# Moving row-maximum matmuls between two PSUM banks in the first attention layer, and starting the second layer's probability sum with a copy

A Trainium2 kernel in raw Bass, reviewed for correctness before it was run.

## The reference

~~~python
import numpy as np
import jax
import jax.numpy as jnp
def _softmax(x, axis=-1):
    return jax.nn.softmax(x, axis=axis)
def _gelu(x):
    return jax.nn.gelu(x, approximate=True)
def _silu(x):
    return jax.nn.silu(x)
def _sigmoid(x):
    return jax.nn.sigmoid(x)
def _layernorm(x, axis=-1, eps=1e-5):
    m = jnp.mean(x, axis=axis, keepdims=True)
    v = jnp.var(x, axis=axis, keepdims=True)
    return (x - m) / jnp.sqrt(v + eps)
def _scatter_add(tgt, idx, src, axis=0):
    return tgt.at[idx].add(src)
def _segment_sum(src, seg, n):
    return jax.ops.segment_sum(src, seg, n)
kernel_name = 'mk_conv_seq_d2_conv_nchw256_95fe4f'
def setup_inputs(seed: int = 0):
    np.random.seed(seed)
    _w = jnp.asarray
    def _rec_inputs():
        import jax
        import jax.numpy as jnp
        _gk = jax.random.key(seed)
        x = -0.0002928 + 1 * jax.random.normal(jax.random.fold_in(_gk, 1), (4, 256, 64, 64), jnp.float32)
        return x
    x = _rec_inputs()
    def _L0_conv_setup():
        import jax, jax.numpy as jnp
        import numpy as np
        B, C, H, W = (4, 256, 64, 64)
        CQK = C // 8
        key = jax.random.key(seed)
        ks = jax.random.split(key, 4)
        scale = 0.02
        x = jax.random.normal(ks[0], (B, C, H, W), dtype=jnp.float32)
        Wq = jax.random.normal(ks[1], (CQK, C), dtype=jnp.float32) * scale
        bq = jnp.zeros((CQK,), dtype=jnp.float32)
        Wk = jax.random.normal(ks[2], (CQK, C), dtype=jnp.float32) * scale
        bk = jnp.zeros((CQK,), dtype=jnp.float32)
        Wv = jax.random.normal(ks[3], (C, C), dtype=jnp.float32) * scale
        bv = jnp.zeros((C,), dtype=jnp.float32)
        gamma = jnp.ones((1,), dtype=jnp.float32)
        return {'x': x, 'Wq': Wq, 'bq': bq, 'Wk': Wk, 'bk': bk, 'Wv': Wv, 'bv': bv, 'gamma': gamma}
    _L0_conv_all = _L0_conv_setup()
    _L0_conv_in = {k: v for k, v in _L0_conv_all.items() if k in ('Wq', 'bq', 'Wk', 'bk', 'Wv', 'bv', 'gamma', )}
    del _L0_conv_all
    def _L1_conv_setup():
        import jax, jax.numpy as jnp
        import numpy as np
        B, C, H, W = (8, 256, 64, 64)
        def conv1x1(x, w, b):
            return jnp.einsum('oc,nchw->nohw', w, x) + b[None, :, None, None]
        def maxpool2(x):
            return jax.lax.reduce_window(x, -jnp.inf, jax.lax.max, (1, 1, 2, 2), (1, 1, 2, 2), 'VALID')
        key = jax.random.key(seed)
        ks = jax.random.split(key, 10)
        d = C // 8
        dv = C // 2
        s = 0.05
        return {'x': jax.random.normal(ks[0], (B, C, H, W), jnp.float32), 'theta_w': jax.random.normal(ks[1], (d, C), jnp.float32) * s, 'theta_b': jax.random.normal(ks[2], (d,), jnp.float32) * s, 'phi_w': jax.random.normal(ks[3], (d, C), jnp.float32) * s, 'phi_b': jax.random.normal(ks[4], (d,), jnp.float32) * s, 'g_w': jax.random.normal(ks[5], (dv, C), jnp.float32) * s, 'g_b': jax.random.normal(ks[6], (dv,), jnp.float32) * s, 'out_w': jax.random.normal(ks[7], (C, dv), jnp.float32) * s, 'out_b': jax.random.normal(ks[8], (C,), jnp.float32) * s, 'gamma': jnp.array([0.3], jnp.float32)}
    _L1_conv_all = _L1_conv_setup()
    _L1_conv_in = {k: v for k, v in _L1_conv_all.items() if k in ('theta_w', 'theta_b', 'phi_w', 'phi_b', 'g_w', 'g_b', 'out_w', 'out_b', 'gamma', )}
    del _L1_conv_all
    return {
        "x": x,
        "L0_conv_Wq": _L0_conv_in["Wq"],
        "L0_conv_bq": _L0_conv_in["bq"],
        "L0_conv_Wk": _L0_conv_in["Wk"],
        "L0_conv_bk": _L0_conv_in["bk"],
        "L0_conv_Wv": _L0_conv_in["Wv"],
        "L0_conv_bv": _L0_conv_in["bv"],
        "L0_conv_gamma": _L0_conv_in["gamma"],
        "L1_conv_theta_w": _L1_conv_in["theta_w"],
        "L1_conv_theta_b": _L1_conv_in["theta_b"],
        "L1_conv_phi_w": _L1_conv_in["phi_w"],
        "L1_conv_phi_b": _L1_conv_in["phi_b"],
        "L1_conv_g_w": _L1_conv_in["g_w"],
        "L1_conv_g_b": _L1_conv_in["g_b"],
        "L1_conv_out_w": _L1_conv_in["out_w"],
        "L1_conv_out_b": _L1_conv_in["out_b"],
        "L1_conv_gamma": _L1_conv_in["gamma"],
    }
def reference(x, L0_conv_Wq, L0_conv_bq, L0_conv_Wk, L0_conv_bk, L0_conv_Wv, L0_conv_bv, L0_conv_gamma, L1_conv_theta_w, L1_conv_theta_b, L1_conv_phi_w, L1_conv_phi_b, L1_conv_g_w, L1_conv_g_b, L1_conv_out_w, L1_conv_out_b, L1_conv_gamma):
    import jax
    import jax.numpy as jnp
    def _L0_conv_ref(x, Wq, bq, Wk, bk, Wv, bv, gamma):
        import jax, jax.numpy as jnp
        import numpy as np
        B, C, H, W = (4, 256, 64, 64)
        CQK = C // 8
        b, c, h, w = x.shape
        n = h * w
        xf = x.reshape(b, c, n)
        q = jnp.einsum('oc,bcn->bon', Wq, xf) + bq[:, None]
        k = jnp.einsum('oc,bcn->bon', Wk, xf) + bk[:, None]
        v = jnp.einsum('oc,bcn->bon', Wv, xf) + bv[:, None]
        scores = jnp.einsum('bci,bcj->bij', q, k)
        attn = jax.nn.softmax(scores, axis=1)
        out = gamma * jnp.einsum('bcn,bnm->bcm', v, attn) + xf
        return out.reshape(b, c, h, w)
    def _L1_conv_ref(x, theta_w, theta_b, phi_w, phi_b, g_w, g_b, out_w, out_b, gamma):
        import jax, jax.numpy as jnp
        import numpy as np
        B, C, H, W = (8, 256, 64, 64)
        def conv1x1(x, w, b):
            return jnp.einsum('oc,nchw->nohw', w, x) + b[None, :, None, None]
        def maxpool2(x):
            return jax.lax.reduce_window(x, -jnp.inf, jax.lax.max, (1, 1, 2, 2), (1, 1, 2, 2), 'VALID')
        n, c, h, w = x.shape
        N, M = (h * w, h // 2 * (w // 2))
        theta = conv1x1(x, theta_w, theta_b).reshape(n, c // 8, N).transpose(0, 2, 1)
        phi = maxpool2(conv1x1(x, phi_w, phi_b)).reshape(n, c // 8, M)
        energy = jnp.einsum('nid,ndj->nij', theta, phi)
        attention = jax.nn.softmax(energy, axis=-1)
        g = maxpool2(conv1x1(x, g_w, g_b)).reshape(n, c // 2, M)
        out = jnp.einsum('ncj,nij->nci', g, attention)
        out = out.reshape(n, c // 2, h, w)
        out = conv1x1(out, out_w, out_b)
        return gamma * out + x
    def _gn(v, G=32, eps=1e-5):
        B_, C_, H_, W_ = v.shape
        g = v.reshape(B_, G, C_ // G, H_, W_)
        m = jnp.mean(g, axis=(2, 3, 4), keepdims=True)
        s = jnp.var(g, axis=(2, 3, 4), keepdims=True)
        return ((g - m) / jnp.sqrt(s + eps)).reshape(v.shape)
    def _ln_c(v, eps=1e-6):
        m = jnp.mean(v, axis=1, keepdims=True)
        s = jnp.var(v, axis=1, keepdims=True)
        return (v - m) / jnp.sqrt(s + eps)
    def _ln_t(v, eps=1e-5):
        m = jnp.mean(v, axis=-1, keepdims=True)
        s = jnp.var(v, axis=-1, keepdims=True)
        return (v - m) / jnp.sqrt(s + eps)
    def _to_tokens(v):
        B_, C_, H_, W_ = v.shape
        return v.reshape(B_, C_, H_ * W_).transpose(0, 2, 1)
    def _from_tokens(t, like):
        B_, C_, H_, W_ = like.shape
        return t.transpose(0, 2, 1).reshape(B_, C_, H_, W_)
    x = _L0_conv_ref(x, L0_conv_Wq, L0_conv_bq, L0_conv_Wk, L0_conv_bk, L0_conv_Wv, L0_conv_bv, L0_conv_gamma)
    x = _L1_conv_ref(x, L1_conv_theta_w, L1_conv_theta_b, L1_conv_phi_w, L1_conv_phi_b, L1_conv_g_w, L1_conv_g_b, L1_conv_out_w, L1_conv_out_b, L1_conv_gamma)
    return x
_drawn_inputs = setup_inputs
def setup_inputs(seed=0):
    import zlib
    import numpy as np
    out = dict(_drawn_inputs(seed))
    spreads = {'L0_conv_bq': (0.0, 0.8), 'L0_conv_bk': (0.0, 0.8), 'L0_conv_bv': (0.0, 0.1)}
    factors = {'L0_conv_Wq': 4.597,
     'L0_conv_Wk': 4.713,
     'L0_conv_Wv': 4.238,
     'L1_conv_theta_b': 8.0,
     'L1_conv_phi_b': 8.0,
     'L1_conv_g_b': 6.535,
     'L1_conv_out_b': 3.998}
    for name, (base, spread) in spreads.items():
        noise = np.random.default_rng([zlib.crc32(name.encode()), seed]).standard_normal(out[name].shape)
        drawn = base * np.exp(spread * noise) if base else spread * noise
        out[name] = jnp.asarray(drawn.astype(out[name].dtype))
    for name, factor in factors.items():
        out[name] = (out[name] * factor).astype(out[name].dtype)
    return out
~~~

## The kernel before

This version passed the check below.

Parts that the change does not touch are left out, as marked.

~~~python
from collections import namedtuple
from contextlib import ExitStack
import concourse.bass as bass
from concourse import mybir
B, C, N = 4, 256, 4096
P = 128
DK = C // 8
DV = C // 2
CT = C // P
R3 = 3 * DK
CH = 512
NCH = N // CH
SUBS = CH // P
IMG_W = 64
PW = IMG_W // 2
KT = (N // P, N // 4 // P)
KC = (N // CH, N // 4 // CH)
VT = (CT, 1)
WCOLS = 2 * P + C + DV
W_KQ, W_V, W_G = (0, P), 2 * P, 2 * P + C
COL_KQ, COL_BV, COL_BG, COL_BO, COL_G0, COL_G1 = (0, 1), 2, 4, 5, 7, 8
NCOLS = 9
PHASE = NCH * KT[0], NCH * KT[1]
IMAGE = sum(PHASE)
TILES = B * IMAGE
RING = 4
SRING = 3
AHEAD, SPLIT_AHEAD, SUM_AHEAD = 3, 2, 2
QSLOTS = 12
ASLOTS, PSLOTS = 4, 2
X0, X1, Y, S0, S1, S2, O0, A = range(8)
Job = namedtuple("Job", "name l b c k")
Entry = namedtuple("Entry", "place job")
# ... lines 34 to 39 left out
    return l, b, n, t
def chunk_no(l, b, n):
    return (2 * b + l) * NCH + n
def chunk_before(l, b, n):
    k = chunk_no(l, b, n) - 1
    return (k // NCH % 2, k // (2 * NCH), k % NCH) if k >= 0 else None
def wide(l, b, n):
    return l == 0 and n < NCH - 1
def gated(l, b):
    return l == 1 or b == 0
def begin_step(h, ahead):
    l, b, _, _ = tile_at(h)
    return max(h - ahead, tile_no(l, b, 0) if gated(l, b) else 0)
def begun_at(g, ahead):
    return [h for h in range(g, min(g + ahead + 1, TILES)) if begin_step(h, ahead) == g]
def make_plan():
    before, during, bank = {}, {}, {}
    def on(job, at):
        bank[job] = at
        return job
    def maxima(l, b, n, kc, sub, at):
        return on(Job("ST", l, b, n, kc * SUBS + sub), at)
    def project0(b, c, banks):
        k, v0, v1 = banks
        return (on(Job("K0", 0, b, c, 0), k), Job("K0L", 0, b, c, 0),
                on(Job("V0", 0, b, c, 0), v0), Job("V0L", 0, b, c, 0),
                on(Job("V0", 0, b, c, 1), v1), Job("V0L", 0, b, c, 1))
    def rounding(l, b, c):
        return [Job("X", l, b, c, 0)] + [Job("XL", l, b, c, k) for k in range(CT)]
    def put(g, place, *jobs):
        for job in jobs:
            during.setdefault(g, []).append(Entry(place, job))
    turn = [X1, Y, S0, S1, S2]
    st_turn = [X0, O0, A]
    begin = [*rounding(0, 0, 0), *rounding(0, 0, 1)]
    for c in range(NCH):
        k, kl, v0, vl0, v1, vl1 = project0(0, c, [turn[(3 * c + i) % len(turn)] for i in range(3)])
        st = [maxima(0, 0, 0, c - 1, s, st_turn[(4 * c + s) % 3]) for s in range(SUBS)] if c else []
        begin += st[:2] + [k, v0, kl] + st[2:] + [vl0, v1, vl1]
        if c + 2 < NCH:
            begin += rounding(0, 0, c + 2)
    begin += [maxima(0, 0, 0, NCH - 1, s, (X0, O0, A, X1)[s]) for s in range(SUBS)]
    begin.append(on(Job("M", 0, 0, 0, 0), X0))
    before[0] = begin
    for b in range(B):
        more = b + 1 < B
        for n in range(NCH):
            g = tile_no(0, b, n)
            prev = chunk_before(0, b, n)
            if prev is not None:
                if wide(*prev):
                    for k in range(SUBS):
                        put(g + 1 + k, 1, Job("R", *prev, k))
                    put(g + 1 + SUBS, 1, Job("D2", *prev, 0))
                else:
                    put(g, 1, on(Job("D2", *prev, 0), X1))
                if prev[0] == 0:
                    c, h = prev[2], g + 1 + SUBS
                    put(h + 1, 1, Job("N", *prev, 0))
                    put(h + 3, 1, Job("N", *prev, 1))
                    put(h + 5, 1, Job("X", 1, b, c, 0))
                    put(h + 6, 1, Job("XL", 1, b, c, 0))
                    put(h + 8, 1, Job("XL", 1, b, c, 1))
                    put(h + 10, 1, on(Job("K1", 1, b, c, 0), X1))
                    put(h + 11, 1, Job("K1K", 1, b, c, 0), Job("K1Q", 1, b, c, 0))
                    put(h + 12, 1, Job("K1M", 1, b, c, 0), Job("K1L", 1, b, c, 0))
                    put(h + 13, 3, on(Job("G1", 1, b, c, 0), X1))
                    put(h + 15, 1, on(Job("T1", 1, b, c, 0), X1))
                    put(h + 16, 1, Job("T1L", 1, b, c, 0))
                else:
                    for k in range(CT):
                        put(g + 3 + 2 * k, 1, on(Job("Z", *prev, k), X1))
                        put(g + 3 + 1 + 2 * k, 1, Job("ZA", *prev, k))
            put(g + 22, 1, Job("XB", 0, b, n, 0))
            if n + 1 < NCH:
                steps = sorted([(t, 3 if t else 1, X0) for t in range(26) if t not in (3, 6)]
                               + [(t, 1, X1) for t in (8, 11, 14, 18 if n else 17, 22, 23, 24, 25)], key=lambda e: e[:2])
                for i, (t, place, at) in enumerate(steps):
                    put(g + t, place, maxima(0, b, n + 1, i // SUBS, i % SUBS, at))
                put(g + 27, 1, Job("M", 0, b, n + 1, 0))
            else:
                for i, (t, place, at) in enumerate([(t, 3, X0) for t in range(28)]):
                    put(g + t, place, maxima(1, b, i // SUBS, 0, i % SUBS, at))
                if more:
                    for c in range(2):
                        put(g + 20 + 5 * c, 1, Job("X", 0, b + 1, c, 0))
                        put(g + 21 + 5 * c, 1, Job("XL", 0, b + 1, c, 0))
                        put(g + 23 + 5 * c, 1, Job("XL", 0, b + 1, c, 1))
            if wide(0, b, n):
                put(g + KT[0] - SUM_AHEAD, 3, Job("PL", 0, b, n, 0))
            if wide(0, b, n):
                put(g + KT[0], 1, on(Job("D1", 0, b, n, 0), X1))
            else:
                put(g + KT[0] - 1, 2, on(Job("D1", 0, b, n, 0), X1))
        last, c = (0, b, NCH - 1), NCH - 1
        d2 = on(Job("D2", *last, 0), X0)
        k1, g1 = on(Job("K1", 1, b, c, 0), X0), on(Job("G1", 1, b, c, 0), S0)
        t1 = on(Job("T1", 1, b, c, 0), S0)
        st = [maxima(1, b, 0, 1, s, (X1, Y, S1, S2)[s]) for s in range(SUBS)]
        m0 = on(Job("M", 1, b, 0, 0), X1)
        add = [Job("N", *last, k) for k in range(CT)]
        rnd = rounding(1, b, c)
        k1k, k1q, k1m, k1l = (Job(name, 1, b, c, 0) for name in ("K1K", "K1Q", "K1M", "K1L"))
        t1l = Job("T1L", 1, b, c, 0)
        if more:
            k0, k0l, v00, v00l, v01, v01l = project0(b + 1, 0, (S1, Y, S0))
            k1_, k1_l, v10, v10l, v11, v11l = project0(b + 1, 1, (S2, X1, S1))
            k2, k2l, v20, v20l, v21, v21l = project0(b + 1, 2, (O0, Y, X1))
            before[tile_no(1, b, 0)] = [
                d2, k0, v00, *add, v01, *rnd, k0l, v00l, v01l, k1_, v10, k1_l, v10l, v11, v11l,
                k1, *rounding(0, b + 1, 2), k1k, g1, k1m, t1, *rounding(0, b + 1, 3), *st, k2, v20, m0,
                k1q, k1l, t1l, k2l, v20l]
        else:
            before[tile_no(1, b, 0)] = [d2, *add, *rnd, k1, k1k, g1, k1m, t1, *st, m0, k1q, k1l, t1l]
        for n in range(NCH):
            g = tile_no(1, b, n)
            if n:
                prev = (1, b, n - 1)
                put(g, 1, on(Job("D2", *prev, 0), X0))
                for k in range(CT):
                    put(g + 2 + 2 * k, 3, on(Job("Z", *prev, k), X0))
                    put(g + 2 + 1 + 2 * k, 3, Job("ZA", *prev, k))
                if n + 1 < NCH:
                    put(g, 1, Job("M", 1, b, n + 1, 0))
                if n in (4, 5):
                    for i in range(2):
                        put(g + 5 + i, 1, maxima(1, b, NCH - 1, 0, 2 * (n - 4) + i, X1))
            else:
                for s in range(SUBS):
                    put(g + s, 3, maxima(1, b, 1, 1, s, X0))
                put(g + 5, 1, Job("M", 1, b, 1, 0))
            put(g + KT[1] - 1, 2, on(Job("D1", 1, b, n, 0), X0))
            if n + 2 < NCH:
                for s, (t, place) in enumerate(((4, 3), (5, 3), (6, 3), (7, 3))):
                    put(g + t, place, maxima(1, b, n + 2, 1, s, Y))
            if more:
                if n < NCH - 1:
                    for s, (t, place, at) in enumerate(((2, 3, Y), (3, 3, Y), (5, 3, X0), (6, 3, X0))):
                        put(g + t, place, maxima(0, b + 1, 0, n, s, at))
                if n == NCH - 2:
                    for s in range(SUBS):
                        put(g + 4 + s, 3, maxima(0, b + 1, 0, NCH - 1, s, Y))
                if n == NCH - 1:
                    put(g, 1, Job("M", 0, b + 1, 0, 0))
        if more:
            g = tile_no(1, b, 0)
            put(g, 1, v21)
            put(g + 1, 1, v21l)
            k_at = {3: 2, 4: 8 + 3, 5: 16 + 4, 6: 32 + 1, 7: 40 + 1}
            v_at = {3: (5, 8), 4: (8 + 6, 16 + 1), 5: (24, 24 + 3),
                    6: (PHASE[1] + 8, PHASE[1] + 11), 7: (PHASE[1] + 14, PHASE[1] + 17)}
            for c in range(3, NCH):
                k, kl, v0, vl0, v1, vl1 = project0(b + 1, c, (X1, X1, X1))
                put(g + k_at[c], 3, k)
                put(g + k_at[c] + 2, 1, kl)
# ... lines 195 to 202 left out
    tail = (1, B - 1, NCH - 1)
    end = [on(Job("D2", *tail, 0), X0)]
    end += [on(Job("Z", *tail, k), (X0, X1)[k]) for k in range(CT)] + [Job("ZA", *tail, k) for k in range(CT)]
    for entries in during.values():
        entries.sort(key=lambda e: e.place)
    return before, during, end, bank
BEFORE, DURING, END, BANK = make_plan()
# ... lines 210 to 217 left out
USE, USES = {}, [0] * 8
ROUND, HIGH = {}, {}
LAST_READ = []
ROW_OF = {}
for _job in job_order():
# ... lines 223 to 225 left out
    if _job.name == "X":
        ROUND[_job] = len(ROUND)
        LAST_READ.append(Job("G1", 1, _job.b, _job.c, 0) if _job.l else Job("V0", 0, _job.b, _job.c, 1))
    if _job.name in ("M", "D2") and _job not in BANK and not (_job.name == "D2" and wide(*_job[1:4])):
        ROW_OF[_job] = sum(j.name == _job.name for j in ROW_OF)
    if _job.name in ("K0", "V0", "K1Q", "K1K", "T1"):
        HIGH[_job] = len(HIGH)
LAST_MAX, LAST_ON_Y, LAST_ON = {}, {}, {}
# ... lines 234 to 238 left out
for _g, _jobs in BEFORE.items():
    for _job in _jobs:
        if _job in BANK and BANK[_job] >= S0:
            LAST_ON[_g, BANK[_job]] = _job
def build(nc, x_d, w_d, wo_d, cols_d, y_d):
    f32, f32r = mybir.dt.float32, mybir.dt.float32r
    ALU, ACT, AX = mybir.AluOpType, mybir.ActivationFunctionType, mybir.AxisListType
# ... lines 246 to 248 left out
    spill_v = nc.dram_tensor("spill", [B, C, N], f32, kind="Internal").ap().rearrange("b (t p) n -> p (b t) n", p=P)
    ctx = ExitStack()
    with ctx:
        def sb(name, shape, dt=f32):
            return ctx.enter_context(nc.sbuf_tensor(name, shape, dt))
        def pb(name):
            return ctx.enter_context(nc.psum_tensor(name, [P, CH], f32))
        def sem(name):
            return ctx.enter_context(nc.semaphore(name))
# ... lines 258 to 262 left out
        vl = (sb("vl0", [P, KT[0], C], f32r), sb("vl1", [P, KT[1], DV], f32r))
        prob = sb("prob", [P, RING, CH])
        prob_h = sb("prob_h", [P, RING, CH], f32r)
        prob_l = sb("prob_l", [P, RING, CH], f32r)
        xh = [sb(f"xh{i}", [P, CT, CH], f32r) for i in range(2)]
        xl = [sb(f"xl{i}", [P, CT, CH], f32r) for i in range(2)]
        w_sb = prob[:, :, :].rearrange("p i c -> p (i c)")[:, 0:CT * WCOLS].rearrange("p (t m) -> p t m", t=CT)
        wh = sb("wh", [P, CT, WCOLS], f32r)
        wl = sb("wl", [P, CT, WCOLS], f32r)
# ... lines 272 to 290 left out
        o_ps = [pb(f"o_ps{i}") for i in range(2)]
        acc = pb("acc")
        aux = (pb("aux0"), pb("aux1"), o_ps[1], *s_ps, o_ps[0], acc)
        w_in, cols_in = sem("w_in"), sem("cols_in")
        xa_in = [sem(f"xa_in{i}") for i in range(ASLOTS)]
# ... lines 296 to 299 left out
        s_full, p_ready, ph_ready, pl_ready = sem("s_full"), sem("p_ready"), sem("ph_ready"), sem("pl_ready")
        av_done, acc_done = sem("av_done"), sem("acc_done")
        full = [sem(f"full{i}") for i in range(len(aux))]
        free = [sem(f"free{i}") for i in range(len(aux))]
# ... lines 304 to 334 left out
        KQ_K, KQ_Q, NM = slice(0, 2 * DK), slice(2 * DK, R3), slice(R3, R3 + 2)
        Q_PAD = slice(2 * DK, P)
# ... lines 337 to 339 left out
        def _(sp):
# ... lines 341 to 364 left out
            def entry(job):
                name, l, b, c, k = job
                row = chunk_no(l, b, c)
                if name in ("N", "ZA") and k == CT - 1:
                    store_a(l, b, c)
                elif name == "XL" and l == 1 and k == CT - 1:
                    reload(0, b, c)
                elif name == "M" and job in ROW_OF:
                    i = ROW_OF[job]
                    sp.wait_ge(nm_turn, i + 1)
# ... lines 375 to 380 left out
            with nc.allow_non_contiguous_dma(reason="rows of one value per partition"):
                for g in range(TILES):
# ... lines 383 to 386 left out
                    for e in DURING.get(g, ()):
                        entry(e.job)
                        if e.job.name == "ZA" and e.job.k == CT - 1:
                            late.setdefault(g + 2, []).append(e.job)
                for job in END:
# ... lines 392 to 395 left out
        def _(pool):
# ... lines 397 to 404 left out
            def split_prob(h):
                i = h % RING
                pool.wait_ge(ph_ready, h + 1)
                wait(pool, av_done, h - RING + 1)
                nc.gpsimd.tensor_tensor(out=prob_l[:, i, :], in0=prob[:, i, :], in1=prob_h[:, i, :].bitcast(f32),
                                        op=ALU.subtract).then_inc(pl_ready, 1)
            def entry(job):
                name, l, b, c, k = job
                if name == "XL":
# ... lines 414 to 416 left out
                    nc.gpsimd.tensor_tensor(out=xl[r % 2][:, k, :], in0=src[:, k, :],
                                            in1=xh[r % 2][:, k, :].bitcast(f32),
                                            op=ALU.subtract).then_inc(xl_ready, 1)
                elif name == "N":
                    slot, _ = a_slot(0, b, c)
                    pool.wait_ge(xb_ready, CT * image0(b, c) + CT)
# ... lines 423 to 426 left out
                    nc.gpsimd.tensor_tensor(out=xa[slot][:, k, :], in0=osb[:, k, :], in1=xa[slot][:, k, :],
                                            op=ALU.add).then_inc(x1_ready, 1)
                elif name == "ZA":
                    slot, turn = a_slot(1, b, c)
                    pool.wait_ge(xa_in[slot], 16 * (turn + 1))
# ... lines 432 to 444 left out
        def _(act):
# ... lines 446 to 456 left out
            def exps(h):
                i, s = h % RING, h % SRING
                act.wait_ge(s_full, h + 1)
                wait(act, pl_ready, h - RING + 1)
                wait(act, acc_done, h - RING + 1)
                nc.scalar.activation(prob[:, i, :], s_ps[s][:, :], ACT.Exp).then_inc(p_ready, 1)
                wait(act, av_done, h - RING + 1)
                nc.scalar.activation(prob_h[:, i, :], s_ps[s][:, :], ACT.Exp).then_inc(ph_ready, 1)
            def copy_o(l, b, n):
                act.wait_ge(av_done, tile_no(l, b, n, KT[l] - 1) + 1)
                prev = chunk_before(l, b, n)
                if prev is not None:
                    if prev[0] == 0:
                        act.wait_ge(x1_ready, CT * image0(*prev[1:]) + CT)
# ... lines 471 to 473 left out
            def copy_acc(l, b, n):
                prev = chunk_before(l, b, n)
                if prev is not None:
                    wait_full(act, Job("D1", *prev, 0))
                act.wait_ge(acc_done, tile_no(l, b, n, KT[l] - 1) + 1)
                if not wide(l, b, n):
                    wait(act, y_ready, CT * (image0(b, n) - 1) + 1 if l and n else CT * NCH * b)
                nc.scalar.activation(psums[:, :] if wide(l, b, n) else zc[:, 0, :], acc[:, :],
                                     ACT.Copy).then_inc(psums_ready, 1)
            def biased(l, dst, src, rows):
                return nc.scalar.activation(dst, src, ACT.Identity, bias=cols[rows, COL_KQ[l]:COL_KQ[l] + 1])
            def entry(job):
                name, l, b, c, k = job
                bank = aux[BANK[job]] if job in BANK else None
                if name == "X":
# ... lines 489 to 497 left out
                    nc.scalar.activation(xh[r % 2][:, :, :], src[:, :, :], ACT.Copy).then_inc(xh_ready, 1)
                elif name == "XB":
                    slot, turn = a_slot(0, b, c)
                    act.wait_ge(xa_in[slot], 16 * (turn + 1))
                    if image0(b, c) < ASLOTS:
                        act.wait_ge(xl_ready, CT * ROUND[Job("X", 0, 0, c, 0)] + CT)
                    for ct in range(CT):
                        nc.scalar.activation(xa[slot][:, ct, :], xa[slot][:, ct, :], ACT.Identity,
                                             bias=gbv[:, ct:ct + 1]).then_inc(xb_ready, 1)
                elif name in ("K0", "K1Q"):
                    q = queries[:, q_slot(l, b, c), :]
                    if l:
                        job = Job("K1", 1, b, c, 0)
                        bank = aux[BANK[job]]
                    wait_full(act, job)
                    if l == 0:
                        biased(0, keys[0][KQ_K, chunk(c)], bank[KQ_K, :], KQ_K)
                    biased(l, q[Q_PAD, :], bank[Q_PAD, :], Q_PAD)
                    biased(l, q[0:DK, :], bank[KQ_Q, :], KQ_Q).then_inc(high_ready, 1)
                elif name == "K1K":
                    act.wait_ge(ppool_ready, image0(b, c) + 1)
                    biased(1, keys[1][KQ_K, c * P:(c + 1) * P], ppool[:, :], KQ_K).then_inc(high_ready, 1)
                elif name == "V0":
                    wait_full(act, job)
                    at = c * SUBS + 2 * k
                    nc.scalar.activation(vh[0][:, at:at + 2, :], bank[:, :].rearrange("p (t m) -> p t m", t=2),
                                         ACT.Copy).then_inc(high_ready, 1)
                    p = image0(b, c) + PSLOTS
                    if k == 1 and ASLOTS + PSLOTS <= p < B * NCH:
                        load_p(p)
                elif name == "T1":
                    wait_full(act, job)
                    nc.scalar.activation(vh[1][:, c, :], bank[:, 0:P], ACT.Copy).then_inc(high_ready, 1)
                elif name == "Z":
                    j = image0(b, c)
                    wait(act, y_ready, CT * (j - 1) + k + 1)
                    wait_full(act, Job("D1", 1, b, c, 0))
                    wait_full(act, job)
                    nc.scalar.activation(zc[:, k, :], bank[:, :], ACT.Identity, bias=cb[:, k:k + 1],
                                         scale=cols[:, COL_G1:COL_G1 + 1]).then_inc(free[BANK[job]], 1)
            act.wait_ge(act_setup, 2)
            act.wait_ge(dve_setup, 4)
            for g in range(TILES):
                l, b, n, t = tile_at(g)
                if t == 0 and g:
                    copy_o(*chunk_before(l, b, n))
                for job in BEFORE.get(g, ()):
                    entry(job)
                if t == KT[l] - SUM_AHEAD:
                    copy_acc(l, b, n)
                for h in begun_at(g, AHEAD):
                    exps(h)
                for e in DURING.get(g, ()):
                    entry(e.job)
            copy_o(1, B - 1, NCH - 1)
            for job in END:
                entry(job)
        @block.vector
        def _(dve):
            nc.vector.memset(keys[0][R3:P, :].bitcast(f32), 1.0)
            nc.vector.memset(keys[1][R3:P, :].bitcast(f32), 1.0)
            dve.wait_ge(w_in, 16)
            nc.vector.tensor_copy(wh[:, :, :], w_sb).then_inc(dve_setup, 1)
            dve.wait_ge(dve_setup, 1)
            nc.vector.tensor_tensor(out=wl[:, :, :], in0=w_sb, in1=wh[:, :, :].bitcast(f32),
                                    op=ALU.subtract).then_inc(dve_setup, 1)
            dve.wait_ge(cols_in, 32)
            dve.wait_ge(pool_setup, 2)
            nc.vector.tensor_copy(ident_r[:, :], ident[:, :])
            dve.wait_ge(pe_setup, 1)
            nc.vector.tensor_tensor(out=cb[:, :], in0=cols[:, COL_BO:COL_BO + CT], in1=aux[X0][:, 0:CT],
                                    op=ALU.add).then_inc(dve_setup, 1)
            dve.wait_ge(dve_setup, 3)
            nc.vector.tensor_scalar(cb[:, :], cb[:, :], cols[:, COL_G1:COL_G1 + 1], None,
                                    ALU.mult).then_inc(dve_setup, 1)
            def add_prob(h):
                l, b, n, t = tile_at(h)
                i = h % RING
                dve.wait_ge(p_ready, h + 1)
                if t == 0:
                    wait(dve, psums_ready, chunk_no(l, b, n))
                    prev = chunk_before(l, b, n)
                    if prev is not None and wide(*prev):
                        dve.wait_ge(low_sums, prev[1] * (NCH - 1) + prev[2] + 1)
                    if (h, A) in LAST_ON:
                        wait_free(dve, LAST_ON[h, A])
                elif t == 1:
                    nc.vector.tensor_tensor(out=acc[:, :], in0=prob[:, (h - 1) % RING, :], in1=prob[:, i, :],
                                            op=ALU.add).then_inc(acc_done, 2)
                else:
                    dve.wait_ge(acc_done, h)
                    nc.vector.tensor_tensor(out=acc[:, :], in0=prob[:, i, :], in1=acc[:, :],
                                            op=ALU.add).then_inc(acc_done, 1)
            def copy_o(b, n):
                dve.wait_ge(av_done, tile_no(0, b, n, KT[0] - 1) + 1)
                prev = chunk_before(0, b, n)
                if prev is not None:
                    if prev[0] == 0:
                        dve.wait_ge(x1_ready, CT * image0(*prev[1:]) + CT)
                    else:
                        wait_full(dve, Job("Z", *prev, CT - 1))
                nc.vector.tensor_copy(osb[:, 1, :], o_ps[1][:, :]).then_inc(o_dve, 1)
            def low(dst, src, scalar, hi):
                if scalar is None:
                    return nc.vector.tensor_tensor(out=dst, in0=src, in1=hi.bitcast(f32), op=ALU.subtract)
                return nc.vector.scalar_tensor_tensor(out=dst, in0=src, scalar=scalar, in1=hi.bitcast(f32),
                                                      op0=ALU.add, op1=ALU.subtract)
            def pool_max(dst, src):
                return nc.vector.tensor_reduce(
                    out=dst.rearrange("p (h w) -> p h w", w=PW),
                    in_=src.rearrange("p (h a w b) -> p h w a b", a=2, b=2, w=PW), axis=AX.XY, op=ALU.max)
            chained = [0]
            def chain(ins):
                ins.then_inc(mx_chain, 1)
                chained[0] += 1
                dve.wait_ge(mx_chain, chained[0])
            def maximum(job):
                _, l, b, n, k = job
                bank = aux[BANK[job]]
                kc, sub = divmod(k, SUBS)
                dst = mx1[:, n, sub, kc:kc + 1] if l else mx0[:, sub, kc:kc + 1]
                wait_full(dve, job)
                ins = nc.vector.tensor_reduce(out=dst, in_=bank[:, :], axis=AX.X, op=ALU.max)
                if LAST_MAX[l, b, n] != job:
                    ins.then_inc(free[BANK[job]], 1)
                    return
                chain(ins)
                nm = bank[:, 0:SUBS]
                chain(nc.vector.tensor_reduce(out=nm, in_=mx1[:, n, :, :] if l else mx0[:, :, :], axis=AX.X,
                                              op=ALU.max, negate=True))
                rows = Job("M", l, b, n, 0)
                if rows in BANK:
                    hi, lo = nm_wide[:, :, R3], nm_wide[:, :, R3 + 1]
                else:
                    hi, lo = nm_cols[:, 0:SUBS], nm_cols[:, SUBS:2 * SUBS]
                chain(nc.vector.tensor_copy(hi, nm))
                nc.vector.tensor_tensor(out=lo, in0=nm, in1=hi.bitcast(f32), op=ALU.subtract).then_inc(free[BANK[job]], 1)
                if rows not in BANK:
                    dve.wait_ge(free[BANK[job]], USE[job] + 1)
                    wait(dve, nm_in, 16 * SUBS * ROW_OF[rows])
                    nc.vector.transpose(out=nm_turned[:, :], in_=nm_cols[:, :].bitcast(f32)).then_inc(nm_turn, 1)
            def entry(job):
                name, l, b, c, k = job
                bank = aux[BANK[job]] if job in BANK else None
                if name == "ST":
                    maximum(job)
                elif name == "M" and job in BANK:
                    wait_full(dve, job)
                    nc.vector.tensor_copy(queries[NM, q_slot(l, b, c), :], bank[NM, :]).then_inc(
                        free[BANK[job]], 1)
                elif name == "PL":
                    dve.wait_ge(psums_ready, chunk_no(l, b, c) + 1)
                    nc.vector.tensor_tensor(out=psums_l[:, :], in0=acc[:, :], in1=psums[:, :].bitcast(f32),
                                            op=ALU.subtract).then_inc(low_sums, 1)
                elif name == "D1" and not wide(l, b, c):
                    wait_full(dve, job)
                    nc.vector.reciprocal(rsum[:, :], bank[:, 0:SUBS]).then_inc(free[BANK[job]], 1)
                elif name == "R":
                    sums = Job("D1", l, b, c, 0)
                    bank = aux[BANK[sums]]
                    wait_full(dve, sums)
                    at = slice(k * P, (k + 1) * P)
                    nc.vector.reciprocal(bank[:, at], bank[:, at]).then_inc(inverted, 1)
                elif name == "D2":
                    if job in BANK:
                        wait_full(dve, job)
# ... lines 664 to 670 left out
                    if l == 0:
                        for ct in range(CT):
                            if ct == 1:
                                dve.wait_ge(o_dve, image0(b, c) + 1)
                            nc.vector.scalar_tensor_tensor(
                                out=osb[:, ct, :], in0=osb[:, ct, :], scalar=cols[:, COL_G0:COL_G0 + 1],
                                in1=recip[:, :], op0=ALU.mult, op1=ALU.mult).then_inc(
                                    normed if ct == 0 else done, 1)
                    else:
                        if prev[0] == 0:
                            dve.wait_ge(x1_ready, CT * image0(*prev[1:]) + CT)
                        else:
                            wait_full(dve, Job("Z", *prev, CT - 1))
                        nc.vector.tensor_tensor(out=osb[:, 1, :], in0=osb[:, 0, :], in1=recip[:, :],
                                                op=ALU.mult).then_inc(done, 1)
                elif name == "G1":
                    wait_full(dve, job)
                    prev = image0(b, c) - 1
                    if prev >= 0:
                        wait_full(dve, Job("T1", 1, prev // NCH, prev % NCH, 0))
                    pool_max(gpool[:, :], bank[:, :]).then_inc(free[BANK[job]], 1)
                elif name == "K1":
                    wait_full(dve, job)
                    prev = image0(b, c) - 1
# ... lines 695 to 697 left out
                    pool_max(ppool[:, :], bank[KQ_K, :]).then_inc(ppool_ready, 1)
                elif name == "K1M":
                    at = slice(c * P, (c + 1) * P)
                    dve.wait_ge(high_ready, HIGH[Job("K1K", 1, b, c, 0)] + 1)
                    dve.wait_ge(ppool_ready, image0(b, c) + 1)
                    low(keys[1][LK, at], ppool[K1, :], cols[K1, COL_KQ[1]:COL_KQ[1] + 1],
                        keys[1][K1, at]).then_inc(key1_ready, 1)
                elif name in ("K0L", "K1L"):
                    src_job = Job(name[:2], l, b, c, 0)
                    bank = aux[BANK[src_job]]
# ... lines 708 to 714 left out
                    low(q[LQ, :], bank[KQ_Q, :], cols[KQ_Q, COL_KQ[l]:COL_KQ[l] + 1],
                        q[KQ_Q, :]).then_inc(free[BANK[src_job]], 1)
                elif name == "V0L":
                    src_job = Job("V0", 0, b, c, k)
                    at = c * SUBS + 2 * k
                    dve.wait_ge(high_ready, HIGH[src_job] + 1)
                    low(vl[0][:, at:at + 2, :], aux[BANK[src_job]][:, :].rearrange("p (t m) -> p t m", t=2), None,
                        vh[0][:, at:at + 2, :]).then_inc(free[BANK[src_job]], 1)
                elif name == "T1L":
                    src_job = Job("T1", 1, b, c, 0)
                    dve.wait_ge(high_ready, HIGH[src_job] + 1)
                    low(vl[1][:, c, :], aux[BANK[src_job]][:, 0:P], None,
                        vh[1][:, c, :]).then_inc(free[BANK[src_job]], 1)
            for g in range(TILES):
                l, b, n, t = tile_at(g)
                prev = chunk_before(l, b, n)
                if t == 0 and prev is not None and prev[0] == 0:
                    copy_o(*prev[1:])
                for job in BEFORE.get(g, ()):
                    entry(job)
                fresh = t == KT[l] - SUM_AHEAD
                if not fresh:
                    for h in begun_at(g, SUM_AHEAD):
                        add_prob(h)
# ... lines 739 to 746 left out
        def _(pe):
            mm = nc.tensor.matmul
            pe.wait_ge(cols_in, 32)
            for ct in range(CT):
                last = mm(aux[X0][:, ct:ct + 1], wo[:, ct * P:(ct + 1) * P], cols[:, COL_BG:COL_BG + 1],
                          start=True, stop=True)
            last.then_inc(pe_setup, 1)
# ... lines 754 to 769 left out
            def attend(h, ct):
                l, b, n, t = tile_at(h)
                if ct == 0:
                    if t == 0:
                        prev = chunk_before(l, b, n)
                        if prev is not None:
                            pe.wait_ge(o_act, chunk_no(l, b, n))
                            if prev[0] == 0:
                                pe.wait_ge(o_dve, image0(*prev[1:]) + 1)
                        if n == 0 and l == 0:
                            wait_free(pe, LAST_ON_Y[b])
                        if (h, O0) in LAST_ON:
# ... lines 782 to 804 left out
            def entry(job):
                if job not in BANK:
                    return
                name, l, b, c, k = job
                at, dst = BANK[job], aux[BANK[job]]
                wait(pe, free[at], USE[job])
                if at == Y and l == 1 or at == Y and b > 0:
                    pe.wait_ge(o_dve, image0(b if l else b - 1, NCH - 1) + 1)
                if at == O0 and b > 0:
                    pe.wait_ge(o_act, chunk_no(0, b - 1, NCH - 1) + 1)
                if name == "ST":
# ... lines 816 to 821 left out
                    last = mm(dst[:, :], queries[:, q_slot(l, b, c), sub * P:(sub + 1) * P],
                              keys[l][:, chunk(kc)], start=True, stop=True)
                elif name == "M":
                    wait_free(pe, LAST_MAX[l, b, c])
                    for s in range(SUBS):
                        last = mm(dst[0:R3 + 2, s * P:(s + 1) * P], nm_wide[:, s, :], ident_r[:, :], start=True, stop=True)
                elif name == "D1":
                    pe.wait_ge(psums_ready, chunk_no(l, b, c) + 1)
                    if wide(l, b, c):
# ... lines 831 to 833 left out
                    for s in range(0 if wide(l, b, c) else SUBS):
                        last = mm(dst[:, s:s + 1], zc[:, 0, s * P:(s + 1) * P], ones[:, 0:1], start=True, stop=True)
                elif name == "D2":
                    wait_free(pe, Job("D1", l, b, c, 0))
                    for s in range(SUBS):
                        last = mm(dst[:, s * P:(s + 1) * P], rsum[:, s:s + 1].broadcast_to([P, P]), ident[:, :],
                                  start=True, stop=True)
                elif name == "Z":
                    wait_scaled(pe, l, b, c)
                    last = mm(dst[:, :], wo[:, k * P:(k + 1) * P], osb[:, 1, :], start=True, stop=True)
                elif name in ("K0", "K1"):
                    last = conv(dst[:, :], W_KQ[l], P, ROUND[Job("X", l, b, c, 0)])
                elif name == "G1":
                    last = conv(dst[:, :], W_G, DV, ROUND[Job("X", 1, b, c, 0)])
                elif name == "T1":
                    wait_free(pe, Job("G1", 1, b, c, 0))
                    last = nc.tensor.transpose(dst[:, 0:P], gpool[:, :], ident[:, :])
                elif name == "V0":
                    r = ROUND[Job("X", 0, b, c, 0)]
                    pe.wait_ge(xl_ready, CT * r + CT)
# ... lines 854 to 865 left out
            for g in range(TILES):
# ... lines 867 to 875 left out
                for h in begun_at(g, AHEAD):
                    if not (fresh and h == g + SRING):
                        scores(h)
                entries_at(1)
# ... lines 880 to 888 left out
def kernel(x, L0_conv_Wq, L0_conv_bq, L0_conv_Wk, L0_conv_bk, L0_conv_Wv, L0_conv_bv, L0_conv_gamma,
# ... lines 890 to 917 left out
    ins = [nc.dram_tensor(k, a.shape, f32, kind="ExternalInput").ap() for k, a in arrays.items()]
    y = nc.dram_tensor("y", (B, C, N), f32, kind="ExternalOutput").ap()
# ... lines 920 to 923 left out
~~~

## The change

The change evens out the Vector and Tensor engines' work per step. In the first layer, the 32 row-maximum passes for the next query chunk are spread differently over banks X0 and X1, with one table for an image's first chunk and another for its later chunks. In the second layer, the running sum of probabilities now begins at tile 0 with a copy into `acc`. Tile 1 then joins the ordinary accumulate path, so the two-SBUF-input add remains only in the first layer.

~~~diff
--- before.py
+++ after.py
@@ -111,10 +111,10 @@
                         put(g + 3 + 2 * k, 1, on(Job("Z", *prev, k), X1))
                         put(g + 3 + 1 + 2 * k, 1, Job("ZA", *prev, k))
             put(g + 22, 1, Job("XB", 0, b, n, 0))
             if n + 1 < NCH:
-                steps = sorted([(t, 3 if t else 1, X0) for t in range(26) if t not in (3, 6)]
-                               + [(t, 1, X1) for t in (8, 11, 14, 18 if n else 17, 22, 23, 24, 25)], key=lambda e: e[:2])
+                steps = sorted([(t, 3 if t else 1, X0) for t in range(25) if n == 0 or t not in (3, 6)]
+                               + [(t, 1, X1) for t in ((8, 9, 11, 13, 14) if n else (8, 11, 14)) + (22, 23, 24, 25)], key=lambda e: e[:2])
                 for i, (t, place, at) in enumerate(steps):
                     put(g + t, place, maxima(0, b, n + 1, i // SUBS, i % SUBS, at))
                 put(g + 27, 1, Job("M", 0, b, n + 1, 0))
             else:
@@ -580,9 +580,11 @@
                     if prev is not None and wide(*prev):
                         dve.wait_ge(low_sums, prev[1] * (NCH - 1) + prev[2] + 1)
                     if (h, A) in LAST_ON:
                         wait_free(dve, LAST_ON[h, A])
-                elif t == 1:
+                    if l:
+                        nc.vector.tensor_copy(acc[:, :], prob[:, i, :]).then_inc(acc_done, 1)
+                elif t == 1 and l == 0:
                     nc.vector.tensor_tensor(out=acc[:, :], in0=prob[:, (h - 1) % RING, :], in1=prob[:, i, :],
                                             op=ALU.add).then_inc(acc_done, 2)
                 else:
                     dve.wait_ge(acc_done, h)
~~~

## The check

The check is the build for the chip, then a run in the instruction-level simulator with its race detector on. The run must end, and the outputs must be finite and agree with the reference within bounds. The ways it can end:

A. it passes
B. a data race: two accesses to the same memory (SBUF, PSUM or DRAM) that nothing orders, a PSUM bank conflict among them
C. a semaphore race: a wait that different increments can meet, or an increment or clear that is not ordered with a wait and can change what the wait sees
D. deadlock or hang: instructions wait on each other for ever, whether the build finds the cycle, the simulator stops, or the run times out
E. NaN or inf turns up in an output or on the way
F. wrong values: finite, but they differ from the reference by more than the check allows
G. a read of memory that was never written or still holds another tile's data, or an access out of bounds
H. the build refuses the kernel: no space, an operand or instruction that the hardware rules do not allow, or a check of the builder such as low-precision accumulation
I. the chip stops the program with an error

## The review, before the run

**Number of passes.** Each chunk needs `NCH * SUBS` = 8·4 = 32 maxima.
- For `n == 0`, X0 has 25 steps (0..24) and X1 has 3 + 4, which makes 32.
- For `n > 0`, X0 has 23 (without 3 and 6) and X1 has 5 + 4, which makes 32.
- So `i // SUBS` covers 0..7 and every column of `mx0` is written exactly once. A wrong count would leave columns unwritten or index past the keys.

**Bank X1, `n > 0`.** This deserves the least trust. An ST placed between another job's matmul and that job's release would make PE wait on a release that DVE reaches only after the ST.
- The previous wide D1 goes on X1 at step 0, R runs at 1..4 and D2 at 5.
- With h = g+5, K1 is at 15 and K1L frees it at 17. G1 is at 18 and T1 at 20, with T1L freeing it at 21.
- The new steps 8, 9, 11, 13, 14 all fall between D2 and K1, and 22..25 follow T1L. No ST falls inside another tenancy.
- Back-to-back pairs 8/9 and 13/14 need DVE to free the bank within one step. Steps 22..25 already worked that way. DVE's `add_prob(g+2)` depends only on earlier PE steps, so no cycle forms.

**Bank X1, `n == 0`.** From the second image on, V0 of chunks 6 and 7 lands at `PHASE[1] + 8, 11, 14, 17`, which is steps 8, 11, 14, 17 of this chunk. The ST steps 8, 11, 14 are a subset of the old ones; 17 is simply dropped. D2 at 0 and Z at 3 and 5 precede them.

**Bank X0.** In these chunks only ST uses it. Adding steps 3 and 6 and dropping 25 makes an unbroken run, each guarded by `wait(pe, free[at], USE[job])`.

**The last maximum moves banks.** It was (25, 3, X0); it is now (25, 1, X1).
- `maximum` takes scratch `nm` and the release from `BANK[job]`, so both follow the move.
- `dve.wait_ge(free[BANK[job]], USE[job] + 1)` is met only by its own release: PE had already waited for all earlier ones.
- X1's next tenant is D1 at g+32, behind that release.
- The `mx_chain` wait sits on the last DVE reduce, as before.
- M stays at g+27 and no other M falls between, so the `nm_turn` order is unchanged.
- The DMA into the query rows still follows every ST read.

**`acc`, layer 1.** The tile-0 copy follows `wait(dve, psums_ready, chunk_no(l, b, n))`. ACT has therefore finished `copy_acc` for the previous chunk, which itself waited for that chunk's last add.
- The preceding chunk is never wide (`(0, b, 7)` or layer 1), so no PL read of `acc` is pending.
- Bank A serves as an aux bank only in `before[0]`, so PE does not touch it here.
- The copy adds no wait that the old tile-0 branch lacked, so it adds no deadlock edge.

**`acc_done` counts.** Layer 1 goes from 0, 2, 1… to 1, 1, 1…, with the same total. Tile 1 takes the `else` branch and waits `acc_done >= h`, which the copy supplies. Layer 0 keeps 0, 2, 1….
- The copy's increment is ordered after earlier ones through `psums_ready`.
- ACT reuses a `prob` slot after `acc_done >= h - RING + 1`. That now covers the copy's read directly.

**Operands and numerics.** The copy is fp32 SBUF to a full fp32 PSUM bank, which the Trainium skill's "PSUM — Partial Sum Buffer" page allows VectorE to write. Tile 1 reads one PSUM operand. The sum is still p0 + p1 + …, so values do not change. `prob` is complete after `p_ready >= h + 1`.

**Residual doubt.** The V0L placement and the release in wide D2 are in omitted lines. The X1 windows used for `n == 0` are not new, and for `n > 0` step 8 was already legal after D2.

Chances: A 91%, B 2%, C 2%, D 3%, E 0.3%, F 1%, G 0.3%, H 0.3%, I 0.1%.

Forecast: A

## The result

The version passed the check. It also gave the right result on a Trainium2 chip.

## An earlier try

An earlier version of this change deadlocked:

~~~text
DeadlockException: Deadlock detected!
simulate(): machine quiescent with 7 timeline(s) still parked — deadlock:
  core 0 I-16535: parked on SemWait { wait: SyncWait { sync_type: semaphore, id: 123, ant_name: Some("full1"), wait_mode: sem_ge_imm, wait_value: Some(123), wait_reg: None }, receive_overhead_ns: 7 }
  core 0 I-16537: parked on DeviceAcquire { device: Engine { engine: DVE, component: WAIT_STAGE }, role: OTHER, parts: DeviceParts { mask: 65535, mode: 0 } }
  core 0 I-16539: parked on DeviceAcquire { device: Engine { engine: DVE, component: WAIT_STAGE }, role: OTHER, parts: DeviceParts { mask: 65535, mode: 0 } }
  core 0 I-1836: parked on SemWait { wait: SyncWait { sync_type: semaphore, id: 118, ant_name: Some("ph_ready"), wait_mode: sem_ge_imm, wait_value: Some(334), wait_reg: None }, receive_overhead_ns: 8 }
  core 0 I-206: parked on SemWait { wait: SyncWait { sync_type: semaphore, id: 149, ant_name: Some("nm_turn"), wait_mode: sem_ge_imm, wait_value: Some(16), wait_reg: None }, receive_overhead_ns: 0 }
[cut]
~~~

From that version to this one:

~~~diff
--- before.py
+++ after.py
@@ -106,20 +106,20 @@
                     put(h + 13, 3, on(Job("G1", 1, b, c, 0), X1))
                     put(h + 15, 1, on(Job("T1", 1, b, c, 0), X1))
                     put(h + 16, 1, Job("T1L", 1, b, c, 0))
                 else:
                     for k in range(CT):
                         put(g + 3 + 2 * k, 1, on(Job("Z", *prev, k), X1))
                         put(g + 3 + 1 + 2 * k, 1, Job("ZA", *prev, k))
             put(g + 22, 1, Job("XB", 0, b, n, 0))
             if n + 1 < NCH:
-                steps = sorted([(t, 3 if t else 1, X0) for t in range(25) if t not in (3, 6)]
-                               + [(t, 1, X1) for t in (8, 9, 11, 13, 14, 22, 23, 24, 25)], key=lambda e: e[:2])
+                steps = sorted([(t, 3 if t else 1, X0) for t in range(25) if n == 0 or t not in (3, 6)]
+                               + [(t, 1, X1) for t in ((8, 9, 11, 13, 14) if n else (8, 11, 14)) + (22, 23, 24, 25)], key=lambda e: e[:2])
                 for i, (t, place, at) in enumerate(steps):
                     put(g + t, place, maxima(0, b, n + 1, i // SUBS, i % SUBS, at))
                 put(g + 27, 1, Job("M", 0, b, n + 1, 0))
             else:
                 for i, (t, place, at) in enumerate([(t, 3, X0) for t in range(28)]):
                     put(g + t, place, maxima(1, b, i // SUBS, 0, i % SUBS, at))
                 if more:
                     for c in range(2):
                         put(g + 20 + 5 * c, 1, Job("X", 0, b + 1, c, 0))
@@ -149,19 +149,19 @@
                 d2, k0, v00, *add, v01, *rnd, k0l, v00l, v01l, k1_, v10, k1_l, v10l, v11, v11l,
                 k1, *rounding(0, b + 1, 2), k1k, g1, k1m, t1, *rounding(0, b + 1, 3), *st, k2, v20, m0,
                 k1q, k1l, t1l, k2l, v20l]
         else:
             before[tile_no(1, b, 0)] = [d2, *add, *rnd, k1, k1k, g1, k1m, t1, *st, m0, k1q, k1l, t1l]
         for n in range(NCH):
             g = tile_no(1, b, n)
             if n:
                 prev = (1, b, n - 1)
-                put(g, 3, on(Job("D2", *prev, 0), X0))
+                put(g, 1, on(Job("D2", *prev, 0), X0))
                 for k in range(CT):
                     put(g + 2 + 2 * k, 3, on(Job("Z", *prev, k), X0))
                     put(g + 2 + 1 + 2 * k, 3, Job("ZA", *prev, k))
                 if n + 1 < NCH:
                     put(g, 1, Job("M", 1, b, n + 1, 0))
                 if n in (4, 5):
                     for i in range(2):
                         put(g + 5 + i, 1, maxima(1, b, NCH - 1, 0, 2 * (n - 4) + i, X1))
             else:
~~~

## Which parts matter

Each of these was run through the same check:

- the change without its part at lines 115 to 116 (from `steps = sorted([(t, 3 if t else 1, X0) for t in range(26) if t not in `) of the kernel before: passed the check
- the change without its part at lines 584 to 584 (from `elif t == 1:`) of the kernel before: passed the check

## Why

**Earlier try: which instruction stopped.** The first parked wait is `full1`, value 123. `full1` belongs to `aux[1]`, bank X1. The count below assumes one increment per job and program-order numbering, because the helpers are left out.

X1 uses in the earlier try:
- The opening of `before[0]`: 5 projections and 1 maximum, 6.
- Image 0, layer 0: 7 × 3 for K1, G1, T1; 7 × 9 maxima; 8 D1. That is 92, running total 98.
- `before` of layer 1: `st[0]`, `m0`, `v10`. With `v21` at its step 0 that is 4, total 102.
- Layer 1: 4 maxima, 5 K0 and 6 V0, total 117.
- Image 1, chunk 0: D2 and two Z, total 120. Then come the maximum and the V0 of chunk 6, both at step 8, total 122.

Use 123 is the maximum at step 9. The other printed waits agree:
- `PHASE` is 256 and 64, so step 9 of image 1 is tile 329. With PE stopped there, `scores(332)` has been issued but `scores(333)` has not. `ph_ready` therefore never reaches 334.
- `nm_turn` 16 is row 15. Fourteen M rows belong to image 0 and one to chunk 0 of image 1, so row 15 is that image's chunk 1, due at step 27.

**The cycle.** On PE, the V0 at `PHASE[1] + 8` comes before the maximum at step 9, which waits at `wait(pe, free[at], USE[job])` for V0's release. On DVE, that maximum's `wait_full(dve, job)` comes before the V0L that gives the release. V0L's place is in left-out lines, but the stop itself shows that it comes later. PE waits for DVE's V0L, and DVE waits at the earlier maximum for PE.

**What cured it.** The table now uses `((8, 9, 11, 13, 14) if n else (8, 11, 14))`. Chunk 0 keeps only X1 steps that the kernel before already used. X0 makes up the two passes with steps 3 and 6, through `n == 0 or t not in (3, 6)`. Both tables give 32.

The same edit put layer 1's D2 back from place 3 to place 1, as in the kernel before. The earlier try had passed image 0's layer-1 phase with place 3, so that move did not cause this stop. Whether place 3 would have held in later images is not run.

**Later chunks.** For `n > 0`, wide D2 is at step 5 and K1 at 15, with K1L at 17. G1 is at 18 and T1 at 20, with T1L at 21. Steps 8, 9, 11, 13, 14 and 22 to 25 lie outside those tenancies. A maximum moved to step 16 would come before K1L and close the same kind of cycle (not run).

**The copy into `acc`.** In layer 1, `nc.vector.tensor_copy(acc[:, :], prob[:, i, :])` follows `wait(dve, psums_ready, chunk_no(l, b, n))`, so ACT has finished reading the previous sum. The chunk before a layer-1 chunk is never wide, so no PL read is pending.

The copy raises `acc_done` by 1 and tile 1 waits `dve.wait_ge(acc_done, h)`. The chunk total stays 8. Had tile 1 kept its `acc_done, 2` add beside the copy, each layer-1 chunk would count 9, and later waits would pass one more tile early for each such chunk (not run).

**The parts.** The old step table with the new copy passed. So did the change without the part at `elif t == 1:`, which reads as the whole second hunk, copy included. Neither part leans on the other. No timing is shown, so the evidence does not say what either part gains.

## On a chip

The bank cycle depends on program order, so it would stop a chip as well (not run). The check counts a PSUM bank conflict among its data races, and this version passed it. The Trainium skill's "PSUM — Partial Sum Buffer" page says a collision on a chip ends in an error status and mostly in wrong data. The chip run reported above gave the right result, which agrees for the run made.

## The review in hindsight

The review was right. The deciding step was to list each X1 tenancy and ask whether a maximum fell inside one: "An ST placed between another job's matmul and that job's release would make PE wait on a release that DVE reaches only after the ST." That is the mechanism that stopped the earlier try.

It also treated `n == 0` apart from the later chunks. It found the next image's V0 at `PHASE[1] + 8, 11, 14, 17` and closed the case with "The ST steps 8, 11, 14 are a subset of the old ones". That argument holds without the left-out V0L lines, because the kernel before had passed with those steps.

It did not say why steps 9 and 13 were kept out of the first chunk. For step 9, the earlier try supplies the reason.

## What to carry to other kernels

When matmuls move to another PSUM bank in a hand-made schedule, list every tenant of that bank with its filling and releasing step, including work that another image or layer prefetches into the same steps. If a later fill of the bank waits for a tenant's release, and the consumer of that later fill stands before the release on the releasing engine's in-order queue, the two engines deadlock. Check each boundary trip separately: one table for all chunks stopped here, and a separate table for the first chunk passed. When a deadlock report gives semaphore values, count uses up to them, since one value can name the exact job and step.
